# A change to a kernel

A Trainium2 kernel in raw Bass. Each change is traced through the code before it is run; then its result is given, and at the end why.

## The inputs

From the reference program:

~~~python
kernel_name = 'mk_lm_tower_d1_tok_ids1024_r4_4e2a29'
~~~

The reference program's inputs, by name, type and shape:

~~~text
x: int32 [4, 512]
L0_tok_weight: float32 [256, 50257]
L0_tok_bias: float32 [256]
L0_attn_x_r: float32 [1, 1, 256]
L0_attn_x_w: float32 [1, 1, 256]
L0_attn_x_k: float32 [1, 1, 256]
L0_attn_x_v: float32 [1, 1, 256]
L0_attn_x_a: float32 [1, 1, 256]
L0_attn_x_g: float32 [1, 1, 256]
L0_attn_w0: float32 [1, 1, 256]
L0_attn_w1: float32 [256, 64]
L0_attn_w2: float32 [64, 256]
L0_attn_a0: float32 [1, 1, 256]
L0_attn_a1: float32 [256, 64]
L0_attn_a2: float32 [64, 256]
L0_attn_v0: float32 [1, 1, 256]
L0_attn_v1: float32 [256, 32]
L0_attn_v2: float32 [32, 256]
L0_attn_g1: float32 [256, 128]
L0_attn_g2: float32 [128, 256]
L0_attn_k_k: float32 [1, 1, 256]
L0_attn_k_a: float32 [1, 1, 256]
L0_attn_r_k: float32 [4, 64]
L0_attn_Wr: float32 [256, 256]
L0_attn_Wk: float32 [256, 256]
L0_attn_Wv: float32 [256, 256]
L0_attn_Wo: float32 [256, 256]
L0_attn_ln_w: float32 [256]
L0_attn_ln_b: float32 [256]
L0_ffn_w_red: float32 [256, 16]
L0_ffn_wg: float32 [8, 16]
L0_ffn_W1: float32 [8, 256, 512]
L0_ffn_b1: float32 [8, 512]
L0_ffn_W2: float32 [8, 512, 256]
L0_ffn_b2: float32 [8, 256]
~~~

## The kernel

This version passes the check below. Parts that the changes do not touch are left out, as marked.

~~~python
import functools
from contextlib import ExitStack
import concourse.bass as bass
from concourse import mybir
F32 = mybir.dt.float32
U32 = mybir.dt.uint32
ALU = mybir.AluOpType
ACT = mybir.ActivationFunctionType
AX = mybir.AxisListType
B, T, C = 4, 512, 256
H, HS = 4, 64
L = 32
TILES = T // L
CH = 2
SLABS = TILES // CH
BLK = CH * B
NT = BLK * L
UN = CH * H
GR = 2 * H
SL = CH * L
E, HID, G = 8, 512, 16
HC = HID // 128
FT = 4
FN = FT * 128
ROUTE = """wgsq wgsum wgmax wginv lg2 topi topf count scan_t more start tiles end base passed start2 place place2 place3 owner owner2 esum score""".split()
SORTED = TILES + E - 1
PAIRS = (SORTED - 2) // 2
DECAY = -0.6065306597126334
LIFT, LN2 = 20, 0.6931471805599453
LN_EPS, GN_EPS, KEY_LEAST = 1e-5, 0.00064, 1e-24
ORDER = """Q.X0:0 F.xn:2 P.norm:1 O.red:-1 Q.T0:0 P.v:1 Q.X1:0 P.lv:1 Q.T1:0 P.lwa:1 F.xT:2 O.yn:-1 Q.X2:0 P.vga:1 F.xx:2 Q.T2:0
P.key:1 P.wup:1 Q.W0:0 O.zT:-1 P.lg:1 Q.X3:0 P.cum:1 P.vc:1 P.decay:1 Q.T3:0 P.rt:1 Q.A0:0 P.kP:1 P.ar:1 P.tokk:1
P.bP:1 Q.S0:0 P.k:2 P.M:1 F.stats:3 F.rstd:3 P.q:1 O.out:-1 Q.W1:0 P.g:1 O.add:-1 Q.A1:0 P.tokb:1 P.masks:1 Q.S1:0
O.sq:0 P.r:2""".split()
MIXES = ["x_k", "x_r", "x_v", "x_w", "x_a", "x_g"]
HEADED = ["k_k", "k_a", "a0"]
CONSTS = [("ident", 128), ("ones_bd", 128), ("tri", B * SL), ("within", 2 * L), ("pairs", L), ("eye", L), ("low", 4 * L), ("iota", E),
          ("before", 128), ("tile_rows", TILES), ("tile_no", SORTED), ("mixes", 2 * len(MIXES)), ("headed", 2 * len(HEADED)), ("r_k_of", H),
          ("ln_rows", 2 * C)]
def routed(step):
    return ROUTE.index(step) + 1
def turns():
    steps = [(step[:step.index(":")], int(step[step.index(":") + 1:])) for step in ORDER]
    least, most = min(ahead for _, ahead in steps), max(ahead for _, ahead in steps)
    for turn in range(-most, SLABS - least):
        for step, ahead in steps:
            if 0 <= turn + ahead < SLABS:
                yield step, turn + ahead
def build(nc, table, tokens, tok_bias, consts, W, w1, w2, a1, a2, v1, v2, g1, g2, w_red, wg, W1, b1, W2, b2, sorted_x, sorted_o, out):
    ctx = ExitStack()
    with ctx:
        def sem(name):
            return ctx.enter_context(nc.semaphore(name))
        at = [0]
        WORDS = 52000
        arena = ctx.enter_context(nc.sbuf_tensor("arena", [128, WORDS], F32))
        def carve(*dims):
            n = 1
            for d in dims:
                n *= d
            flat = arena[:, at[0]:at[0] + n]
            at[0] += n
            assert at[0] <= WORDS, at[0]
            if len(dims) == 1:
                return flat
            names = "abcdef"[:len(dims)]
            return flat.rearrange(f"p ({' '.join(names)}) -> p {' '.join(names)}",
                                  **{k: d for k, d in zip(names[:-1], dims[:-1])})
# ... lines 69 to 86 left out
        ident = cst["ident"]
# ... lines 88 to 121 left out
        esum, score = carve(TILES), carve(TILES)
        pickedT = carve(TILES * 128)
        wred_sb = carve(2, G)
        wg_sb, wgn, wgsq, wgT = carve(G), carve(G), carve(G), carve(E)
        wgs = carve(2)
        b2_sb = carve(C)
        W1_sb = carve(E * 2 * HID)
        W2_sb = carve(E * HC * C)
        b1_sb = carve(E * HID)
        ones_sb = carve(128)
        keep_e = carve(E * TILES)
        count, upto_t, start_t = carve(E, TILES), carve(E, TILES), carve(E, TILES)
        more, tiles_e, end_e, base_e = carve(E, TILES), carve(E), carve(E), carve(E)
        place_e, place_f = carve(TILES, E), carve(TILES)
        place = carve(TILES).bitcast(U32)
        passed, owner_f = carve(SORTED, E), carve(SORTED)
        owner = carve(SORTED).bitcast(U32)
        x_s = [carve(C) for _ in range(2)]
        x_sT = [carve(2, 128) for _ in range(2)]
        h_pre = [carve(HID) for _ in range(2)]
        h_act = [carve(HID) for _ in range(2)]
        hT = [carve(HC, 128) for _ in range(2)]
        o_s = [carve(C) for _ in range(2)]
        back = carve(TILES, C)
        ps = ctx.enter_context(nc.psum_tensor("ps", [128, 8, 512], F32))
        names = """route consts_in bias_in wk_in wr_in weights_in ids_in rows_in0 rows_in1 rows_in zeroed m_half w_half s_half biased res_ok stats1_ok
        mom1_ok sd1_ok rstd1_ok lessm_ok xn_ok xT_ps xT_carry xT_ok xx_ok mix_ok k_ps kk_ok sq_ok r_ps v_ps v_ok lv_ps lv_ok
        vd_ok lwa_ps la_ok vga_ps a_ok t1_ok vg_ok vs_ok v2_ok wup_ps sig_ok lg_ps g_ps g_ok cum_ps invp_ok nrm_ps nmax_ok
        lnk_ok key_ok rk_ok ar_ok rt_ps rt_ok kP_ok bP_ok tokk_ps tokk_ok tokb_ps tokb_ok vsum_ok vmean_ok vc_ok rtv_ok
        rtvb_ok m_ps nb_ok t0_ok u_ok x_ps x_ok t_ps t_ok w_ps w_ok sa_ps sa_ok s_ps y_ps s_ok0 s_sum s_ok1 ysq_ok yvar_ok
        lny_ok yrs_ok yn_ok yg_ok z_ok zT_ps zT_ok o_ps slab_ok ffn_in stats2_ok mom2_ok sd2_ok rstd2_ok xn2_ok xT2_ps xT2_ok
        red_ps red_ok wgsd_ok wgn_ok wgT_ps wgT_ok lg2_ps topv_ok onehot_ok dif_ok exp_ok picked_ok pT_ps pT_ok b2_ps b2_ok
        zero_ok cleared ffn_set wexp_in tot_ps place_u owner_u scattered xs_in0 xs_in1 xsT_ps xsT_ok h_ps pre_ok act_ok hT_ps
        hT_ok o2_ps o2_ok o_out0 o_out1 back_in0 back_in1 back_in2 back_in3 final_ok out_done""".split()
        s = {n: sem(n) for n in names}
        block = ctx.enter_context(nc.Block())
        def after(engine, name, n, most=None):
            if n > 0:
                engine.wait_ge(s[name], n if most is None else min(n, most))
        def quarter(b):
            return slice(L * b, L * b + L)
        def half(e):
            return slice(HS * e, HS * e + HS)
        def by_group(x):
            return x.rearrange("p (g c t) -> p g c t", g=GR, c=CH)
        def pair(x, h2):
            return x[:, h2 * NT:(h2 + 1) * NT]
        def chunk(x, h2, c):
            return x[:, h2 * NT + c * 128:h2 * NT + (c + 1) * 128]
        def flat(x):
            return x.rearrange("p a b -> p (a b)")
        def per_unit(x):
            return x.rearrange("p c (h i) -> p (c h) i", h=H)
        @block.sync
        def _(sp):
            sp.dma_start(bias_rows, tok_bias[:, :]).then_inc(s["bias_in"], 16)
            sp.dma_start(all_consts, consts[:, :]).then_inc(s["consts_in"], 16)
            sp.dma_start(w_sb["k"], W[1]).then_inc(s["wk_in"], 16)
            sp.dma_start(w_sb["r"], W[0]).then_inc(s["wr_in"], 16)
            sp.dma_start(w_sb["v"], W[2]).then_inc(s["weights_in"], 16)
            for dst, src in ((v1_sb, v1), (w1_sb, w1), (a1_sb, a1), (g1_sb, g1)):
                sp.dma_start(dst, src[:, :, :]).then_inc(s["weights_in"], 16)
            for dst, src, rows in ((w2_sb, w2, 65), (a2_sb, a2, 128), (v2_sb, v2, 33), (g2_sb, g2, 128)):
                sp.dma_start(dst[0:rows, :], src[:, :]).then_inc(s["weights_in"], 16)
            sp.dma_start(w_sb["o"], W[3]).then_inc(s["weights_in"], 16)
            sp.wait_ge(s["zero_ok"], 1)
            sp.dma_start(sorted_x.rearrange("(q p) c -> p q c", p=128),
                         zero_row.unsqueeze(1).broadcast_to([128, SORTED, C])).then_inc(s["cleared"], 16)
            sp.wait_ge(s["slab_ok"], SLABS)
            sp.dma_start(wred_sb, w_red[:, :, :]).then_inc(s["ffn_in"], 16)
            sp.dma_start(wg_sb[0:E, :], wg[:, :]).then_inc(s["ffn_in"], 16)
            sp.dma_start(b2_sb[0:E, :], b2[:, :]).then_inc(s["ffn_in"], 16)
            for e in range(E):
                sp.dma_start(W1_sb[:, e * 2 * HID:(e + 1) * 2 * HID], W1[e]).then_inc(s["wexp_in"], 16)
                sp.dma_start(W2_sb[:, e * HC * C:(e + 1) * HC * C], W2[e]).then_inc(s["wexp_in"], 16)
            sp.dma_start(b1_sb, b1[:, :]).then_inc(s["wexp_in"], 16)
            sp.wait_ge(s["scattered"], 16 * TILES)
            for q in range(2):
                sp.dma_start(x_s[q], sorted_x[q * 128:(q + 1) * 128, :]).then_inc(s[f"xs_in{q}"], 16)
            def load(q, b):
                sp.wait_ge(s["xsT_ps"], q - 1)
                sp.dma_start(x_s[b], sorted_x[bass.ds(q * 128, 128), :]).then_inc(s[f"xs_in{b}"], 16)
            def store(q, b):
                sp.wait_ge(s["o2_ok"], q + 1)
                sp.dma_start(sorted_o[bass.ds(q * 128, 128), :], o_s[b]).then_inc(s[f"o_out{b}"], 16)
            load(2, 0)
            load(3, 1)
            with sp.Fori(1, PAIRS) as j:
                for b in range(2):
                    load(2 * j + b + 2, b)
                    store(2 * j + b - 2, b)
            for q in range(2 * PAIRS, SORTED + 2):
                if q + 2 < SORTED:
                    load(q + 2, q % 2)
                store(q - 2, q % 2)
            for t in range(TILES):
                sp.wait_ge(s["final_ok"], t + 1)
                sp.dma_start(out[t], res[:, t, :]).then_inc(s["out_done"], 16)
            sp.wait_ge(s["out_done"], 16 * TILES)
        @block.gpsimd
        def _(pool):
            P = nc.gpsimd
            pool.dma_start(ids, tokens[:, :]).then_inc(s["ids_in"], 16)
            pool.wait_ge(s["ids_in"], 16)
            for t in range(TILES):
                pool.indirect_dma_start(out=res[:, t, :], out_offset=None, in_=table[:, :],
                                        in_offset=bass.IndirectOffsetOnAxis(ap=ids[:, t:t + 1], axis=0)
                                        ).then_inc(s[f"rows_in{t // CH}" if t < 2 * CH else "rows_in"], 16)
            pool.wait_ge(s["consts_in"], 16)
            pool.wait_ge(s["bias_in"], 16)
            def emit(step, i):
                n, par = i + 1, i % 2
                if step == "F.stats":
                    pool.wait_ge(s["biased"], n)
                    rows = res[:, i * CH:(i + 1) * CH, :]
                    P.tensor_tensor(rows, rows, bias_rows.unsqueeze(1).broadcast_to([128, CH, C]), ALU.add).then_inc(s["res_ok"], 1)
                elif step == "P.lv":
                    pool.wait_ge(s["v_ok"], n)
                    P.tensor_tensor(v2nd, v, v, ALU.subtract).then_inc(s["vd_ok"], 1)
                elif step == "P.vga":
                    pool.wait_ge(s["vg_ok"], n)
                    pool.wait_ge(s["vd_ok"], n)
                    P.tensor_tensor(v2nd, v2nd, vgate, ALU.mult).then_inc(s["vs_ok"], 1)
                    pool.wait_ge(s["vs_ok"], n)
                    P.tensor_tensor(v2nd, v2nd, v, ALU.add).then_inc(s["v2_ok"], 1)
                elif step == "P.g":
                    P.tensor_tensor(gw[par], gate, ln_w.unsqueeze(1).broadcast_to([128, CH, C]), ALU.mult)
                elif step == "P.vc":
                    pool.wait_ge(s["vmean_ok"], n)
                    P.tensor_tensor(per_unit(vc[par]), per_unit(v2nd), vmean.unsqueeze(2).broadcast_to([128, UN, HS]), ALU.subtract).then_inc(s["vc_ok"], 1)
                elif step == "P.q":
                    pool.wait_ge(s["rt_ok"], n)
                    P.tensor_tensor(per_unit(rtv), per_unit(v2nd), rt.unsqueeze(2).broadcast_to([128, UN, HS]), ALU.mult).then_inc(s["rtv_ok"], 1)
                    pool.wait_ge(s["rtv_ok"], n)
                    P.tensor_tensor(rtv, rtv, ln_b.unsqueeze(1).broadcast_to([128, CH, C]), ALU.add).then_inc(s["rtvb_ok"], 1)
                    pool.wait_ge(s["rtvb_ok"], n)
                    pool.wait_ge(s["g_ok"], n)
                    P.tensor_tensor(qg[par], rtv, gate, ALU.mult)
                elif step == "O.yn":
                    pool.wait_ge(s["yn_ok"], n)
                    P.tensor_tensor(yn, yn, gw[par], ALU.mult).then_inc(s["yg_ok"], 1)
                    pool.wait_ge(s["yg_ok"], n)
                    P.tensor_tensor(z, yn, qg[par], ALU.add).then_inc(s["z_ok"], 1)
            for step, i in turns():
                emit(step, i)
            pool.wait_ge(s["cleared"], 16)
            pool.wait_ge(s["place_u"], 1)
            pool.wait_ge(s["xn2_ok"], TILES)
            for t in range(TILES):
                pool.indirect_dma_start(out=sorted_x[:, :], out_offset=bass.IndirectOffsetOnAxis(ap=place[:, t:t + 1], axis=0),
                                        in_=xn2[:, t, :], in_offset=None).then_inc(s["scattered"], 16)
            for b in range(2):
                pool.wait_ge(s[f"o_out{b}"], 16 * ((SORTED + 1 - b) // 2))
            for t in range(TILES):
                pool.indirect_dma_start(out=back[:, t, :], out_offset=None, in_=sorted_o[:, :],
                                        in_offset=bass.IndirectOffsetOnAxis(ap=place[:, t:t + 1], axis=0)
                                        ).then_inc(s[f"back_in{t // FT}"], 16)
        @block.scalar
        def _(act):
            A = nc.scalar
# ... lines 282 to 284 left out
            def emit(step, i):
# ... lines 286 to 296 left out
                elif step == "F.xT":
                    after(act, "mix_ok", 6 * i)
                    A.copy(xT[:, :, 0, :], xT[:, :, CH, :]).then_inc(s["xT_carry"], 1)
                    act.wait_ge(s["xT_carry"], n)
                    act.wait_ge(s["xT_ps"], n)
                    A.copy(xT[:, :, 1:CH + 1, :], ps[:, 0, :].rearrange("p (a c t) -> p a c t", a=2, c=CH)).then_inc(s["xT_ok"], 1)
                elif step == "P.k":
                    act.wait_ge(s["k_ps"], n)
# ... lines 305 to 314 left out
                elif step == "P.v":
                    A.preload_act_table_set("sigmoid_and_others")
                    act.wait_ge(s["v_ps"], n)
                    A.copy(flat(v), ps[:, 3, :]).then_inc(s["v_ok"], 1)
                elif step == "P.lv":
                    act.wait_ge(s["lv_ps"], n)
                    A.copy(low_v[0:32, :], ps[0:32, 0, 0:NT]).then_inc(s["lv_ok"], 1)
                elif step == "P.lwa":
                    act.wait_ge(s["lwa_ps"], n)
                    A.activation(low_w[0:64, :], ps[0:64, 1, 0:NT], ACT.Tanh)
                    A.copy(low_a[64:128, :], ps[64:128, 1, 0:NT]).then_inc(s["la_ok"], 1)
                elif step == "P.vga":
                    act.wait_ge(s["vga_ps"], n)
# ... lines 328 to 342 left out
                elif step == "P.g":
                    act.wait_ge(s["g_ps"], n)
                    A.copy(flat(gate), ps[:, 0, :]).then_inc(s["g_ok"], 1)
                elif step == "P.decay":
                    act.wait_ge(s["cum_ps"], n)
# ... lines 348 to 359 left out
                elif step == "P.rt":
                    act.wait_ge(s["rt_ps"], n)
                    after(act, "rtv_ok", i)
                    A.copy(rt, ps[:, 1, 0:UN]).then_inc(s["rt_ok"], 1)
                elif step == "P.tokk":
                    act.wait_ge(s["tokk_ps"], n)
                    A.copy(flat(k_tok[par]), ps[:, 0, :]).then_inc(s["tokk_ok"], 1)
                elif step == "P.tokb":
                    act.wait_ge(s["tokb_ps"], n)
                    A.copy(flat(b_tok[par]), ps[:, 1, :]).then_inc(s["tokb_ok"], 1)
                elif step == "Q.W0":
                    act.wait_ge(s["w_ps"], 2 * i + 1)
                    A.copy(w_s, ps[:, 4, 0:C]).then_inc(s["w_ok"], 1)
                elif step == "Q.A0":
                    act.wait_ge(s["sa_ps"], 2 * i + 1)
                    A.copy(sa, ps[:, 4, C:2 * C]).then_inc(s["sa_ok"], 1)
                elif step == "Q.W1":
                    act.wait_ge(s["w_ps"], 2 * i + 2)
                    A.copy(w_s, ps[:, 4, 0:C]).then_inc(s["w_ok"], 1)
                elif step == "Q.A1":
                    act.wait_ge(s["sa_ps"], 2 * i + 2)
                    A.copy(sa, ps[:, 4, C:2 * C]).then_inc(s["sa_ok"], 1)
                elif step == "O.sq":
                    act.wait_ge(s["y_ps"], 2 * i + 2)
# ... lines 384 to 389 left out
                elif step == "O.zT":
                    act.wait_ge(s["zT_ps"], n)
                    A.copy(flat(zT), ps[:, 7, :]).then_inc(s["zT_ok"], 1)
            for step, i in turns():
                emit(step, i)
# ... lines 395 to 398 left out
            for t in range(0, TILES, FT):
                act.wait_ge(s["xT2_ps"], t // FT + 1)
                nc.scalar.copy(xT2[:, :, t * 128:(t + FT) * 128], ps[:, 2 * (t // FT % 2):2 * (t // FT % 2) + 2, :]).then_inc(s["xT2_ok"], 1)
            for t in range(TILES // FT):
                act.wait_ge(s["red_ps"], t + 1)
                nc.scalar.copy(red[0:G, t * FN:(t + 1) * FN], ps[0:G, 6 + t % 2, :]).then_inc(s["red_ok"], 1)
            act.wait_ge(s["dif_ok"], 1)
            nc.scalar.activation(ex, ex, ACT.Exp).then_inc(s["exp_ok"], 1)
            def copy_x(q, b):
                act.wait_ge(s["xsT_ps"], q + 1)
                if not isinstance(q, int) or q >= 2:
                    act.wait_ge(s["h_ps"], q - 1)
                nc.scalar.copy(x_sT[b], ps[:, b, 0:256].rearrange("p (a t) -> p a t", a=2)).then_inc(s["xsT_ok"], 1)
            def gelu_h(q, b):
                act.wait_ge(s["pre_ok"], q + 1)
                nc.scalar.activation(h_act[b], h_pre[b], ACT.Gelu).then_inc(s["act_ok"], 1)
            def copy_h(q, b):
                act.wait_ge(s["hT_ps"], q + 1)
                nc.scalar.copy(hT[b], ps[:, 4 + b, :].rearrange("p (a t) -> p a t", a=HC)).then_inc(s["hT_ok"], 1)
            def act_tile(q, b, more=2):
                copy_h(q, b)
                if more == 2:
                    copy_x(q + 2, b)
                if more:
                    gelu_h(q + 1, 1 - b)
            copy_x(0, 0)
            copy_x(1, 1)
            gelu_h(0, 0)
            act_tile(0, 0)
            act_tile(1, 1)
            with act.Fori(1, PAIRS) as j:
                for b in range(2):
                    act_tile(2 * j + b, b)
            for q in range(2 * PAIRS, SORTED):
                act_tile(q, q % 2, min(2, SORTED - 1 - q))
        @block.vector
        def _(dve):
            V = nc.vector
            V.memset(zero_row, 0.0).then_inc(s["zero_ok"], 1)
            V.memset(eps_ln, LN_EPS)
            V.memset(eps_gn, GN_EPS)
# ... lines 440 to 450 left out
            dve.wait_ge(s["consts_in"], 16)
            V.tensor_scalar(less_k_a, head_of["k_a"], -1.0, 1.0, ALU.mult, ALU.add).then_inc(s["zeroed"], 1)
            dve.wait_ge(s["bias_in"], 16)
            state_by = state.rearrange("p (b e) h i -> p e b (h i)", e=2)
            ps_state = ps[:, 6:8, 0:C].rearrange("p e (b x) -> p e b x", b=2)
            def mixed(j):
                for p in range(2):
                    last = V.scalar_tensor_tensor(out=mix[j % 3][:, p, :], in0=xx[:, p].rearrange("p b t -> p (b t)"),
                                                  scalar=mixed_by[MIXES[j]][:, p:p + 1],
                                                  in1=xT[:, p, 1:CH + 1, :].rearrange("p c t -> p (c t)"),
                                                  op0=ALU.mult, op1=ALU.add)
                return last
            def emit(step, i):
                n, par = i + 1, i % 2
                t_m, u_m = tu[par][:, 0], tu[par][:, 1]
                if step == "F.stats":
                    dve.wait_ge(*((s["rows_in"], 16 * (TILES - 2 * CH)) if i > 1 else (s[f"rows_in{i}"], 16 * CH)))
                    V.tensor_tensor(xn, res[:, i * CH:(i + 1) * CH, :], bias_rows.unsqueeze(1).broadcast_to([128, CH, C]), ALU.add).then_inc(s["biased"], 1)
                    dve.wait_ge(s["biased"], n)
                    for c in range(CH):
# ... lines 471 to 518 left out
                elif step == "P.vc":
                    dve.wait_ge(s["v2_ok"], n)
                    V.reduce_sum(vsum, per_unit(v2nd), axis=AX.X).then_inc(s["vsum_ok"], 1)
                    dve.wait_ge(s["vsum_ok"], n)
                    V.tensor_scalar(vmean, vsum, 1.0 / HS, None, ALU.mult).then_inc(s["vmean_ok"], 1)
# ... lines 524 to 609 left out
            dve.wait_ge(s["route"], routed("wgsq"))
            V.reduce_sum(wgs[0:E, 0:1], wgsq[0:E, :], axis=AX.X).then_inc(s["route"], 1)
            dve.wait_ge(s["sd2_ok"], 1)
            V.reciprocal(rstd, stdev).then_inc(s["rstd2_ok"], 1)
# ... lines 614 to 638 left out
            V.tensor_tensor(onehot, cst["iota"].unsqueeze(1).broadcast_to([128, TILES, E]),
                            topf[:, :, 0:1].broadcast_to([128, TILES, E]), ALU.is_equal).then_inc(s["onehot_ok"], 1)
            dve.wait_ge(s["ffn_set"], 2)
            dve.wait_ge(s["tot_ps"], 1)
            V.tensor_copy(count, ps[:, 4, 128:256].rearrange("p (t e) -> p e t", e=E)).then_inc(s["route"], 1)
            dve.wait_ge(s["route"], routed("count"))
            V.tensor_tensor_scan(upto_t.rearrange("p e t -> p (e t)"), keep_e, count.rearrange("p e t -> p (e t)"), 0.0,
                                 ALU.mult, ALU.add).then_inc(s["route"], 1)
            dve.wait_ge(s["route"], routed("scan_t"))
            V.tensor_tensor(more, cst["tile_rows"].unsqueeze(1).broadcast_to([128, E, TILES]),
                            upto_t[:, :, TILES - 1:TILES].broadcast_to([128, E, TILES]), ALU.is_lt).then_inc(s["route"], 1)
            V.tensor_tensor(start_t, upto_t, count, ALU.subtract).then_inc(s["route"], 1)
            dve.wait_ge(s["route"], routed("more"))
            V.reduce_sum(tiles_e, more, axis=AX.X).then_inc(s["route"], 1)
            dve.wait_ge(s["route"], routed("tiles"))
            V.tensor_tensor_scan(end_e, ones_sb[:, 0:E], tiles_e, 0.0, ALU.mult, ALU.add).then_inc(s["route"], 1)
            dve.wait_ge(s["route"], routed("end"))
            V.tensor_tensor(base_e, end_e, tiles_e, ALU.subtract).then_inc(s["route"], 1)
            V.tensor_tensor(passed, end_e.unsqueeze(1).broadcast_to([128, SORTED, E]),
                            cst["tile_no"].unsqueeze(2).broadcast_to([128, SORTED, E]), ALU.is_le).then_inc(s["route"], 1)
            dve.wait_ge(s["route"], routed("base"))
            V.scalar_tensor_tensor(out=start_t, in0=base_e.unsqueeze(2).broadcast_to([128, E, TILES]), scalar=128.0, in1=start_t,
                                   op0=ALU.mult, op1=ALU.add).then_inc(s["route"], 1)
            dve.wait_ge(s["route"], routed("start2"))
            V.tensor_tensor(place_e, ps[:, 4, 0:128].rearrange("p (t e) -> p t e", e=E), start_t.rearrange("p e t -> p t e"),
                            ALU.add).then_inc(s["route"], 1)
            dve.wait_ge(s["route"], routed("place"))
            V.tensor_tensor(place_e, place_e, onehot, ALU.mult).then_inc(s["route"], 1)
            dve.wait_ge(s["route"], routed("place2"))
            V.reduce_sum(place_f, place_e, axis=AX.X).then_inc(s["route"], 1)
            dve.wait_ge(s["route"], routed("place3"))
            V.tensor_copy(place, place_f).then_inc(s["place_u"], 1)
            dve.wait_ge(s["route"], routed("passed"))
            V.reduce_sum(owner_f, passed, axis=AX.X).then_inc(s["route"], 1)
            dve.wait_ge(s["route"], routed("owner"))
            V.tensor_scalar(owner_f, owner_f, float(E - 1), None, ALU.min).then_inc(s["route"], 1)
            dve.wait_ge(s["route"], routed("owner2"))
            V.tensor_copy(owner, owner_f).then_inc(s["owner_u"], 1)
            dve.wait_ge(s["exp_ok"], 1)
            V.reduce_sum(esum, ex, axis=AX.X).then_inc(s["route"], 1)
            dve.wait_ge(s["route"], routed("esum"))
            V.reciprocal(score, esum).then_inc(s["route"], 1)
            dve.wait_ge(s["route"], routed("score"))
            dve.wait_ge(s["onehot_ok"], 1)
            V.tensor_tensor(picked, onehot, score.unsqueeze(2).broadcast_to([128, TILES, E]), ALU.mult).then_inc(s["picked_ok"], 1)
            dve.wait_ge(s["picked_ok"], 1)
            for t in range(0, TILES, FT):
                dve.wait_ge(s["pT_ps"], t // FT + 1)
                V.tensor_copy(pickedT[0:E, t * 128:(t + FT) * 128], ps[0:E, 6, :]).then_inc(s["pT_ok"], 1)
            for t in range(TILES):
                dve.wait_ge(s["b2_ps"], t + 1)
                V.tensor_tensor(res[:, t, :], ps[:, 4 + t % 2, 0:C], res[:, t, :], ALU.add).then_inc(s["b2_ok"], 1)
            def pre(q, b):
                e = dve.value_load(owner[0:1, bass.ds(q, 1)], min_val=0, max_val=E - 1)
                dve.wait_ge(s["h_ps"], q + 1)
                V.tensor_tensor(h_pre[b], ps[:, 2 + b, :], b1_sb[:, bass.ds(e * HID, HID)], ALU.add).then_inc(s["pre_ok"], 1)
            def result(q, b):
                dve.wait_ge(s["o2_ps"], q + 1)
                if not isinstance(q, int) or q >= 2:
                    dve.wait_ge(s[f"o_out{b}"], 16 * (q // 2) if isinstance(q, int) else (q - b) * 8)
                V.tensor_copy(o_s[b], ps[:, 6 + b, 0:C]).then_inc(s["o2_ok"], 1)
            dve.wait_ge(s["wexp_in"], 16 * (2 * E + 1))
            dve.wait_ge(s["owner_u"], 1)
            pre(0, 0)
            pre(1, 1)
            result(0, 0)
            pre(2, 0)
            result(1, 1)
            with dve.Fori(1, PAIRS) as j:
                for b in range(2):
                    q = 2 * j + b
                    pre(q + 1, 1 - b)
                    result(q, b)
            for q in range(2 * PAIRS, SORTED):
                if q + 1 < SORTED:
                    pre(q + 1, 1 - q % 2)
                result(q, q % 2)
            for t in range(TILES):
                dve.wait_ge(s[f"back_in{t // FT}"], 16 * FT)
                V.scalar_tensor_tensor(out=res[:, t, :], in0=back[:, t, :], scalar=score[:, t:t + 1], in1=res[:, t, :],
                                       op0=ALU.mult, op1=ALU.add).then_inc(s["final_ok"], 1)
        @block.tensor
        def _(pe):
# ... lines 722 to 726 left out
            def headed(w, src, bank):
                for h2 in range(2):
                    for kt in range(2):
                        last = mul(pair(ps[:, bank, :], h2), w[:, kt, h2 * 128:(h2 + 1) * 128], src[:, kt, :], start=kt == 0, stop=kt == 1)
                return last
            def by_token(w, src, bank):
                for c in range(CH):
                    for kt in range(2):
                        last = mul(ps[:, bank, c * C:(c + 1) * C], src[:, kt, c * 128:(c + 1) * 128], w[:, kt, :], start=kt == 0, stop=kt == 1)
                return last
            def up_by_token(w, src, bank, rows):
                for c in range(CH):
                    last = mul(ps[:, bank, c * C:(c + 1) * C], src[0:rows, c * 128:(c + 1) * 128], w[0:rows, :], start=True, stop=True)
                return last
            def to_tokens(src, bank):
                for c in range(CH):
                    for h2 in range(2):
                        last = nc.tensor.transpose(ps[:, bank, c * C + h2 * 128:c * C + (h2 + 1) * 128], chunk(src, h2, c), ident)
                return last
# ... lines 746 to 1063 left out
            pe.wait_ge(s["wgn_ok"], 1)
            nc.tensor.transpose(ps[0:G, 4, 0:E], wgn[0:E, :], ident[0:E, 0:E]).then_inc(s["wgT_ps"], 1)
            pe.wait_ge(s["wgT_ok"], 1)
            pe.wait_ge(s["red_ok"], TILES // FT)
# ... lines 1068 to 1072 left out
            mm(ps[:, 4, 0:128], cst["before"], onehot.rearrange("p t e -> p (t e)"), start=True, stop=True)
            mm(ps[:, 4, 128:256], ones_sb, onehot.rearrange("p t e -> p (t e)"), start=True, stop=True).then_inc(s["tot_ps"], 1)
            pe.wait_ge(s["route"], routed("place"))
            pe.wait_ge(s["picked_ok"], 1)
# ... lines 1077 to 1082 left out
            for t in range(TILES):
                pe.wait_ge(s["pT_ok"], t // FT + 1)
                if t >= 2:
                    pe.wait_ge(s["b2_ok"], t - 1)
                mm(ps[:, 4 + t % 2, 0:C], pickedT[0:E, t * 128:(t + 1) * 128], b2_sb[0:E, :], start=True, stop=True).then_inc(s["b2_ps"], 1)
            pe.wait_ge(s["b2_ok"], TILES)
            pe.wait_ge(s["wexp_in"], 16 * (2 * E + 1))
            def up_x(q, b):
                pe.wait_ge(s[f"xs_in{b}"], 16 * (q // 2 + 1) if isinstance(q, int) else (q - b) * 8 + 16)
                if not isinstance(q, int) or q >= 2:
                    pe.wait_ge(s["xsT_ok"], q - 1)
                for p in range(2):
                    last = nc.tensor.transpose(ps[:, b, p * 128:(p + 1) * 128], x_s[b][:, p * 128:(p + 1) * 128], ident)
                last.then_inc(s["xsT_ps"], 1)
            def owner_of(q):
                return pe.value_load(owner[0:1, bass.ds(q, 1)], min_val=0, max_val=E - 1)
            def up_h(q, b, e):
                pe.wait_ge(s["xsT_ok"], q + 1)
                if not isinstance(q, int) or q >= 2:
                    pe.wait_ge(s["pre_ok"], q - 1)
                for p in range(2):
                    last = mm(ps[:, 2 + b, :], x_sT[b][:, p, :], W1_sb[:, bass.ds(e * (2 * HID) + p * HID, HID)], start=p == 0, stop=p == 1)
                last.then_inc(s["h_ps"], 1)
            def turn_h(q, b):
                pe.wait_ge(s["act_ok"], q + 1)
                if not isinstance(q, int) or q >= 2:
                    pe.wait_ge(s["hT_ok"], q - 1)
                for m in range(HC):
                    last = nc.tensor.transpose(ps[:, 4 + b, m * 128:(m + 1) * 128], h_act[b][:, m * 128:(m + 1) * 128], ident)
                last.then_inc(s["hT_ps"], 1)
            def down_h(q, b):
                e = owner_of(q)
                pe.wait_ge(s["hT_ok"], q + 1)
                if not isinstance(q, int) or q >= 2:
                    pe.wait_ge(s["o2_ok"], q - 1)
                for m in range(HC):
                    last = mm(ps[:, 6 + b, 0:C], hT[b][:, m, :], W2_sb[:, bass.ds(e * (HC * C) + m * C, C)], start=m == 0, stop=m == HC - 1)
                last.then_inc(s["o2_ps"], 1)
            pe.wait_ge(s["owner_u"], 1)
            def pe_tile(q, b, more=2):
                if more:
                    e = owner_of(q + 1)
                turn_h(q, b)
                if more:
                    up_h(q + 1, 1 - b, e)
                if more == 2:
                    up_x(q + 2, b)
                down_h(q, b)
            up_x(0, 0)
            up_x(1, 1)
            up_h(0, 0, owner_of(0))
            pe_tile(0, 0)
            pe_tile(1, 1)
            with pe.Fori(1, PAIRS) as j:
                for b in range(2):
                    pe_tile(2 * j + b, b)
            for q in range(2 * PAIRS, SORTED):
                pe_tile(q, q % 2, min(2, SORTED - 1 - q))
def kernel(**inputs):
    import numpy as np
    import concourse.bacc as bacc
    from concourse.bass_utils import run_bass_kernel_spmd
    a = {name: np.asarray(value) for name, value in inputs.items()}
    P = "L0_attn_"
    def two(w):
        return np.ascontiguousarray(w.reshape(2, 128, -1).transpose(1, 0, 2))
    row = np.arange(128)
    t = row % L
    col = np.arange(L)
    pos = np.arange(B * SL)
    heads, none = a[P + "r_k"], np.zeros((HS, 1), np.float32)
    f = np.float32
    bd64 = (row[:, None] // 64 == row[None, :] // 64).astype(f)
    strict = (t[:, None] < col[None, :]).astype(f)
    low = [((t[:, None] // w == col[None, :] // w) & (t[:, None] % w >= w // 2) & (col[None, :] % w < w // 2)).astype(f)
           for w in (4, 8, 16, 32)]
    made = {
        "ident": np.eye(128, dtype=f), "ones_bd": bd64,
        "tri": ((row[:, None] // L == pos[None, :] % 128 // L) & (t[:, None] <= pos[None, :] % L + L * (pos[None, :] // 128))).astype(f),
        "within": np.concatenate([strict, (t[:, None] <= col[None, :]).astype(f)], axis=1),
        "pairs": strict * (t[:, None] // 2 == col[None, :] // 2).astype(f),
        "eye": (t[:, None] == col[None, :]).astype(f),
        "low": np.concatenate(low, axis=1),
        "before": (row[:, None] < row[None, :]).astype(f),
        "tile_rows": np.broadcast_to(128 * np.arange(TILES, dtype=f), (128, TILES)),
        "tile_no": np.broadcast_to(np.arange(SORTED, dtype=f), (128, SORTED)),
        "iota": np.broadcast_to(np.arange(E, dtype=f), (128, E)),
        "mixes": np.concatenate([a[P + v].reshape(2, 128).T for v in MIXES], axis=1),
        "headed": np.concatenate([a[P + v].reshape(2, 128).T for v in HEADED], axis=1),
        "r_k_of": np.concatenate([np.block([[heads[2 * h2][:, None], none], [none, heads[2 * h2 + 1][:, None]]]) for h2 in range(2)], axis=1),
        "ln_rows": np.broadcast_to(np.concatenate([a[P + "ln_w"], a[P + "ln_b"]]), (128, 2 * C)),
    }
    arrays = {
        "table": np.ascontiguousarray(a["L0_tok_weight"].T),
        "tokens": np.ascontiguousarray(a["x"].reshape(B, TILES, L).transpose(0, 2, 1).reshape(128, TILES)).view(np.uint32),
        "tok_bias": np.ascontiguousarray(np.broadcast_to(a["L0_tok_bias"], (128, C))),
        "consts": np.ascontiguousarray(np.concatenate([made[name] for name, _ in CONSTS], axis=1)),
        "W": np.stack([two(a[P + "W" + c]) for c in "rkvo"]),
        "w1": two(a[P + "w1"]), "w2": np.concatenate([a[P + "w2"], a[P + "w0"].reshape(1, C)], axis=0),
        "a1": two(a[P + "a1"]), "a2": np.concatenate([a[P + "a2"]] * 2, axis=0),
        "v1": two(a[P + "v1"]), "v2": np.concatenate([a[P + "v2"], a[P + "v0"].reshape(1, C)], axis=0), "g1": two(a[P + "g1"]), "g2": a[P + "g2"],
        "w_red": two(a["L0_ffn_w_red"]), "wg": a["L0_ffn_wg"],
        "W1": np.ascontiguousarray(a["L0_ffn_W1"].reshape(E, 2, 128, HID).transpose(0, 2, 1, 3)),
        "b1": np.ascontiguousarray(np.broadcast_to(a["L0_ffn_b1"].reshape(1, E * HID), (128, E * HID))),
        "W2": np.ascontiguousarray(a["L0_ffn_W2"].reshape(E, HC, 128, C).transpose(0, 2, 1, 3)),
        "b2": a["L0_ffn_b2"],
    }
    arrays = {name: np.ascontiguousarray(value) for name, value in arrays.items()}
    nc = bacc.Bacc("TRN2", target_bir_lowering=False, num_devices=1)
    args = [nc.dram_tensor(name, value.shape, mybir.dt.from_np(value.dtype), kind="ExternalInput").ap()
            for name, value in arrays.items()]
    args += [nc.dram_tensor(name, (SORTED * 128, C), F32, kind="Internal").ap() for name in ("sorted_x", "sorted_o")]
    args.append(nc.dram_tensor("out", (TILES, 128, C), F32, kind="ExternalOutput").ap())
    build(nc, *args)
    got = run_bass_kernel_spmd(nc, [arrays], core_ids=[0]).results[0]["out"]
    return np.ascontiguousarray(np.asarray(got).reshape(TILES, B, L, C).transpose(1, 0, 2, 3).reshape(B, T, C))
~~~

## The check

Each version is built for the chip and then run in the instruction-level simulator with its race detector on. The run must end, and the outputs must be finite and agree with the reference within bounds. A version can fail by a data race, a semaphore race, a deadlock, NaN or inf, wrong values, a read of memory that it has not written, or a refusal by the build. The simulator fills memory that was never written with NaN and refuses most reads of bytes that still belong to an earlier tile.

## Change 1, to the kernel above

~~~diff
--- before.py
+++ after.py
@@ -22,9 +22,9 @@
 HC = HID // 128
 FT = 4
 FN = FT * 128
+WB = 3
 ROUTE = """wgsq wgsum wgmax wginv lg2 topi topf count scan_t more start tiles end base passed start2 place place2 place3 owner owner2 esum score""".split()
 SORTED = TILES + E - 1
-PAIRS = (SORTED - 2) // 2
 DECAY = -0.6065306597126334
 LIFT, LN2 = 20, 0.6931471805599453
 LN_EPS, GN_EPS, KEY_LEAST = 1e-5, 0.00064, 1e-24
@@ -46,7 +46,7 @@
         for step, ahead in steps:
             if 0 <= turn + ahead < SLABS:
                 yield step, turn + ahead
-def build(nc, table, tokens, tok_bias, consts, W, w1, w2, a1, a2, v1, v2, g1, g2, w_red, wg, W1, b1, W2, b2, sorted_x, sorted_o, out):
+def build(nc, table, tokens, tok_bias, consts, W, w1, w2, a1, a2, v1, v2, g1, g2, w_red, wg, W1, W2, b2, sorted_x, sorted_o, out):
     ctx = ExitStack()
     with ctx:
         def sem(name):
@@ -125,9 +125,8 @@
         wg_sb, wgn, wgsq, wgT = carve(G), carve(G), carve(G), carve(E)
         wgs = carve(2)
         b2_sb = carve(C)
-        W1_sb = carve(E * 2 * HID)
+        W1_s = [carve(2 * HID + HC) for _ in range(WB)]
         W2_sb = carve(E * HC * C)
-        b1_sb = carve(E * HID)
         ones_sb = carve(128)
         keep_e = carve(E * TILES)
         count, upto_t, start_t = carve(E, TILES), carve(E, TILES), carve(E, TILES)
@@ -138,8 +137,7 @@
         owner = carve(SORTED).bitcast(U32)
         x_s = [carve(C) for _ in range(2)]
         x_sT = [carve(2, 128) for _ in range(2)]
-        h_pre = [carve(HID) for _ in range(2)]
-        h_act = [carve(HID) for _ in range(2)]
+        h_pre = [carve(HC, 128) for _ in range(2)]
         hT = [carve(HC, 128) for _ in range(2)]
         o_s = [carve(C) for _ in range(2)]
         back = carve(TILES, C)
@@ -151,8 +149,8 @@
         rtvb_ok m_ps nb_ok t0_ok u_ok x_ps x_ok t_ps t_ok w_ps w_ok sa_ps sa_ok s_ps y_ps s_ok0 s_sum s_ok1 ysq_ok yvar_ok
         lny_ok yrs_ok yn_ok yg_ok z_ok zT_ps zT_ok o_ps slab_ok ffn_in stats2_ok mom2_ok sd2_ok rstd2_ok xn2_ok xT2_ps xT2_ok
         red_ps red_ok wgsd_ok wgn_ok wgT_ps wgT_ok lg2_ps topv_ok onehot_ok dif_ok exp_ok picked_ok pT_ps pT_ok b2_ps b2_ok
-        zero_ok cleared ffn_set wexp_in tot_ps place_u owner_u scattered xs_in0 xs_in1 xsT_ps xsT_ok h_ps pre_ok act_ok hT_ps
-        hT_ok o2_ps o2_ok o_out0 o_out1 back_in0 back_in1 back_in2 back_in3 final_ok out_done""".split()
+        zero_ok cleared ffn_set wexp_in tot_ps place_u owner_u scattered xs_in0 xs_in1 xsT_ps xsT_ok h_ps pre_ok act_ok w1_in0 w1_in1 w1_in2
+        o2_ps o2_ok o_out0 o_out1 back_in0 back_in1 back_in2 back_in3 final_ok out_done""".split()
         s = {n: sem(n) for n in names}
         block = ctx.enter_context(nc.Block())
         def after(engine, name, n, most=None):
@@ -192,28 +190,34 @@
             sp.dma_start(wg_sb[0:E, :], wg[:, :]).then_inc(s["ffn_in"], 16)
             sp.dma_start(b2_sb[0:E, :], b2[:, :]).then_inc(s["ffn_in"], 16)
             for e in range(E):
-                sp.dma_start(W1_sb[:, e * 2 * HID:(e + 1) * 2 * HID], W1[e]).then_inc(s["wexp_in"], 16)
                 sp.dma_start(W2_sb[:, e * HC * C:(e + 1) * HC * C], W2[e]).then_inc(s["wexp_in"], 16)
-            sp.dma_start(b1_sb, b1[:, :]).then_inc(s["wexp_in"], 16)
+            def load_w(q):
+                if q >= WB:
+                    sp.wait_ge(s["pre_ok"], q - WB + 1)
+                e = sp.value_load(owner[0:1, q:q + 1], min_val=0, max_val=E - 1)
+                sp.dma_start(W1_s[q % WB], W1[bass.ds(e, 1)].rearrange("e p x -> (e p) x")).then_inc(s[f"w1_in{q % WB}"], 16)
+            def load_x(q):
+                if q >= 2:
+                    sp.wait_ge(s["xsT_ps"], q - 1)
+                sp.dma_start(x_s[q % 2], sorted_x[q * 128:(q + 1) * 128, :]).then_inc(s[f"xs_in{q % 2}"], 16)
+            sp.wait_ge(s["owner_u"], 1)
+            for q in range(WB):
+                load_w(q)
             sp.wait_ge(s["scattered"], 16 * TILES)
-            for q in range(2):
-                sp.dma_start(x_s[q], sorted_x[q * 128:(q + 1) * 128, :]).then_inc(s[f"xs_in{q}"], 16)
-            def load(q, b):
-                sp.wait_ge(s["xsT_ps"], q - 1)
-                sp.dma_start(x_s[b], sorted_x[bass.ds(q * 128, 128), :]).then_inc(s[f"xs_in{b}"], 16)
-            def store(q, b):
+            load_x(0)
+            load_x(1)
+            load_x(2)
+            load_x(3)
+            for q in range(SORTED):
+                if q + 1 + WB < SORTED and q:
+                    load_w(q + 1 + WB)
+                elif not q:
+                    load_w(WB)
+                    load_w(WB + 1)
+                if q + 4 < SORTED:
+                    load_x(q + 4)
                 sp.wait_ge(s["o2_ok"], q + 1)
-                sp.dma_start(sorted_o[bass.ds(q * 128, 128), :], o_s[b]).then_inc(s[f"o_out{b}"], 16)
-            load(2, 0)
-            load(3, 1)
-            with sp.Fori(1, PAIRS) as j:
-                for b in range(2):
-                    load(2 * j + b + 2, b)
-                    store(2 * j + b - 2, b)
-            for q in range(2 * PAIRS, SORTED + 2):
-                if q + 2 < SORTED:
-                    load(q + 2, q % 2)
-                store(q - 2, q % 2)
+                sp.dma_start(sorted_o[q * 128:(q + 1) * 128, :], o_s[q % 2]).then_inc(s[f"o_out{q % 2}"], 16)
             for t in range(TILES):
                 sp.wait_ge(s["final_ok"], t + 1)
                 sp.dma_start(out[t], res[:, t, :]).then_inc(s["out_done"], 16)
@@ -404,33 +408,23 @@
                 nc.scalar.copy(red[0:G, t * FN:(t + 1) * FN], ps[0:G, 6 + t % 2, :]).then_inc(s["red_ok"], 1)
             act.wait_ge(s["dif_ok"], 1)
             nc.scalar.activation(ex, ex, ACT.Exp).then_inc(s["exp_ok"], 1)
-            def copy_x(q, b):
+            def copy_x(q):
+                b = q % 2
                 act.wait_ge(s["xsT_ps"], q + 1)
-                if not isinstance(q, int) or q >= 2:
+                if q >= 2:
                     act.wait_ge(s["h_ps"], q - 1)
                 nc.scalar.copy(x_sT[b], ps[:, b, 0:256].rearrange("p (a t) -> p a t", a=2)).then_inc(s["xsT_ok"], 1)
-            def gelu_h(q, b):
+            def gelu_h(q):
                 act.wait_ge(s["pre_ok"], q + 1)
-                nc.scalar.activation(h_act[b], h_pre[b], ACT.Gelu).then_inc(s["act_ok"], 1)
-            def copy_h(q, b):
-                act.wait_ge(s["hT_ps"], q + 1)
-                nc.scalar.copy(hT[b], ps[:, 4 + b, :].rearrange("p (a t) -> p a t", a=HC)).then_inc(s["hT_ok"], 1)
-            def act_tile(q, b, more=2):
-                copy_h(q, b)
-                if more == 2:
-                    copy_x(q + 2, b)
-                if more:
-                    gelu_h(q + 1, 1 - b)
-            copy_x(0, 0)
-            copy_x(1, 1)
-            gelu_h(0, 0)
-            act_tile(0, 0)
-            act_tile(1, 1)
-            with act.Fori(1, PAIRS) as j:
-                for b in range(2):
-                    act_tile(2 * j + b, b)
-            for q in range(2 * PAIRS, SORTED):
-                act_tile(q, q % 2, min(2, SORTED - 1 - q))
+                nc.scalar.activation(hT[q % 2], h_pre[q % 2], ACT.Gelu).then_inc(s["act_ok"], 1)
+            copy_x(0)
+            copy_x(1)
+            gelu_h(0)
+            for q in range(SORTED):
+                if q + 2 < SORTED:
+                    copy_x(q + 2)
+                if q + 1 < SORTED:
+                    gelu_h(q + 1)
         @block.vector
         def _(dve):
             V = nc.vector
@@ -688,31 +682,22 @@
             for t in range(TILES):
                 dve.wait_ge(s["b2_ps"], t + 1)
                 V.tensor_tensor(res[:, t, :], ps[:, 4 + t % 2, 0:C], res[:, t, :], ALU.add).then_inc(s["b2_ok"], 1)
-            def pre(q, b):
-                e = dve.value_load(owner[0:1, bass.ds(q, 1)], min_val=0, max_val=E - 1)
+            def pre(q):
+                b = q % 2
                 dve.wait_ge(s["h_ps"], q + 1)
-                V.tensor_tensor(h_pre[b], ps[:, 2 + b, :], b1_sb[:, bass.ds(e * HID, HID)], ALU.add).then_inc(s["pre_ok"], 1)
-            def result(q, b):
+                V.tensor_tensor(h_pre[b], ps[:, 2 + b, :].rearrange("p (m t) -> p m t", m=HC),
+                                W1_s[q % WB][:, 2 * HID:2 * HID + HC].unsqueeze(2).broadcast_to([128, HC, 128]), ALU.add).then_inc(s["pre_ok"], 1)
+            def result(q):
+                b = q % 2
                 dve.wait_ge(s["o2_ps"], q + 1)
-                if not isinstance(q, int) or q >= 2:
-                    dve.wait_ge(s[f"o_out{b}"], 16 * (q // 2) if isinstance(q, int) else (q - b) * 8)
+                if q >= 2:
+                    dve.wait_ge(s[f"o_out{b}"], 16 * (q // 2))
                 V.tensor_copy(o_s[b], ps[:, 6 + b, 0:C]).then_inc(s["o2_ok"], 1)
-            dve.wait_ge(s["wexp_in"], 16 * (2 * E + 1))
-            dve.wait_ge(s["owner_u"], 1)
-            pre(0, 0)
-            pre(1, 1)
-            result(0, 0)
-            pre(2, 0)
-            result(1, 1)
-            with dve.Fori(1, PAIRS) as j:
-                for b in range(2):
-                    q = 2 * j + b
-                    pre(q + 1, 1 - b)
-                    result(q, b)
-            for q in range(2 * PAIRS, SORTED):
+            pre(0)
+            for q in range(SORTED):
                 if q + 1 < SORTED:
-                    pre(q + 1, 1 - q % 2)
-                result(q, q % 2)
+                    pre(q + 1)
+                result(q)
             for t in range(TILES):
                 dve.wait_ge(s[f"back_in{t // FT}"], 16 * FT)
                 V.scalar_tensor_tensor(out=res[:, t, :], in0=back[:, t, :], scalar=score[:, t:t + 1], in1=res[:, t, :],
@@ -1086,58 +1071,45 @@
                     pe.wait_ge(s["b2_ok"], t - 1)
                 mm(ps[:, 4 + t % 2, 0:C], pickedT[0:E, t * 128:(t + 1) * 128], b2_sb[0:E, :], start=True, stop=True).then_inc(s["b2_ps"], 1)
             pe.wait_ge(s["b2_ok"], TILES)
-            pe.wait_ge(s["wexp_in"], 16 * (2 * E + 1))
-            def up_x(q, b):
-                pe.wait_ge(s[f"xs_in{b}"], 16 * (q // 2 + 1) if isinstance(q, int) else (q - b) * 8 + 16)
-                if not isinstance(q, int) or q >= 2:
+            pe.wait_ge(s["wexp_in"], 16 * E)
+            def up_x(q):
+                b = q % 2
+                pe.wait_ge(s[f"xs_in{b}"], 16 * (q // 2 + 1))
+                if q >= 2:
                     pe.wait_ge(s["xsT_ok"], q - 1)
                 for p in range(2):
                     last = nc.tensor.transpose(ps[:, b, p * 128:(p + 1) * 128], x_s[b][:, p * 128:(p + 1) * 128], ident)
                 last.then_inc(s["xsT_ps"], 1)
-            def owner_of(q):
-                return pe.value_load(owner[0:1, bass.ds(q, 1)], min_val=0, max_val=E - 1)
-            def up_h(q, b, e):
+            def up_h(q):
+                b = q % 2
+                pe.wait_ge(s[f"w1_in{q % WB}"], 16 * (q // WB + 1))
                 pe.wait_ge(s["xsT_ok"], q + 1)
-                if not isinstance(q, int) or q >= 2:
+                if q >= 2:
                     pe.wait_ge(s["pre_ok"], q - 1)
-                for p in range(2):
-                    last = mm(ps[:, 2 + b, :], x_sT[b][:, p, :], W1_sb[:, bass.ds(e * (2 * HID) + p * HID, HID)], start=p == 0, stop=p == 1)
+                for m in range(HC):
+                    for p in range(2):
+                        last = mm(ps[:, 2 + b, m * 128:(m + 1) * 128], W1_s[q % WB][:, p * HID + m * 128:p * HID + (m + 1) * 128], x_sT[b][:, p, :],
+                                  start=p == 0, stop=p == 1)
                 last.then_inc(s["h_ps"], 1)
-            def turn_h(q, b):
+            def down_h(q):
+                b = q % 2
+                e = pe.value_load(owner[0:1, q:q + 1], min_val=0, max_val=E - 1)
                 pe.wait_ge(s["act_ok"], q + 1)
-                if not isinstance(q, int) or q >= 2:
-                    pe.wait_ge(s["hT_ok"], q - 1)
-                for m in range(HC):
-                    last = nc.tensor.transpose(ps[:, 4 + b, m * 128:(m + 1) * 128], h_act[b][:, m * 128:(m + 1) * 128], ident)
-                last.then_inc(s["hT_ps"], 1)
-            def down_h(q, b):
-                e = owner_of(q)
-                pe.wait_ge(s["hT_ok"], q + 1)
-                if not isinstance(q, int) or q >= 2:
+                if q >= 2:
                     pe.wait_ge(s["o2_ok"], q - 1)
                 for m in range(HC):
                     last = mm(ps[:, 6 + b, 0:C], hT[b][:, m, :], W2_sb[:, bass.ds(e * (HC * C) + m * C, C)], start=m == 0, stop=m == HC - 1)
                 last.then_inc(s["o2_ps"], 1)
             pe.wait_ge(s["owner_u"], 1)
-            def pe_tile(q, b, more=2):
-                if more:
-                    e = owner_of(q + 1)
-                turn_h(q, b)
-                if more:
-                    up_h(q + 1, 1 - b, e)
-                if more == 2:
-                    up_x(q + 2, b)
-                down_h(q, b)
-            up_x(0, 0)
-            up_x(1, 1)
-            up_h(0, 0, owner_of(0))
-            pe_tile(0, 0)
-            pe_tile(1, 1)
-            with pe.Fori(1, PAIRS) as j:
-                for b in range(2):
-                    pe_tile(2 * j + b, b)
-            for q in range(2 * PAIRS, SORTED):
-                pe_tile(q, q % 2, min(2, SORTED - 1 - q))
+            up_x(0)
+            up_x(1)
+            up_h(0)
+            for q in range(SORTED):
+                if q + 1 < SORTED:
+                    up_h(q + 1)
+                if q + 2 < SORTED:
+                    up_x(q + 2)
+                down_h(q)
 def kernel(**inputs):
     import numpy as np
     import concourse.bacc as bacc
@@ -1182,8 +1154,8 @@
         "a1": two(a[P + "a1"]), "a2": np.concatenate([a[P + "a2"]] * 2, axis=0),
         "v1": two(a[P + "v1"]), "v2": np.concatenate([a[P + "v2"], a[P + "v0"].reshape(1, C)], axis=0), "g1": two(a[P + "g1"]), "g2": a[P + "g2"],
         "w_red": two(a["L0_ffn_w_red"]), "wg": a["L0_ffn_wg"],
-        "W1": np.ascontiguousarray(a["L0_ffn_W1"].reshape(E, 2, 128, HID).transpose(0, 2, 1, 3)),
-        "b1": np.ascontiguousarray(np.broadcast_to(a["L0_ffn_b1"].reshape(1, E * HID), (128, E * HID))),
+        "W1": np.concatenate([a["L0_ffn_W1"].reshape(E, 2, 128, HID).transpose(0, 2, 1, 3).reshape(E, 128, 2 * HID),
+                              a["L0_ffn_b1"].reshape(E, HC, 128).transpose(0, 2, 1)], axis=2),
         "W2": np.ascontiguousarray(a["L0_ffn_W2"].reshape(E, HC, 128, C).transpose(0, 2, 1, 3)),
         "b2": a["L0_ffn_b2"],
     }
~~~

### Trace

1. The diff, hunk by hunk.
 - `WB = 3` arrives and `PAIRS` goes. `build` loses the argument `b1`.
 - SBUF: `W1_sb` (8192 words) and `b1_sb` (4096) go. `W1_s`, three slots of 1028 words, arrives. `h_act` goes, and `h_pre` becomes [128, 4, 128].
 - Semaphores: `hT_ps` and `hT_ok` go; `w1_in0..2` arrive.
 - SP: only W2 counts on `wexp_in`. `load_w` and `load_x` are unrolled; stores to `sorted_o` are static.
 - ACT: `copy_h` goes, and `gelu_h` writes `hT` directly.
 - DVE: `pre` adds a per-partition bias broadcast over tokens. Its waits on `wexp_in` and `owner_u` and its owner load go.
 - PE: `turn_h` goes. `up_h` swaps operands and writes bank 2+b in four column groups. Banks 4 and 5 leave the expert loop.
 - Host: W1 and b1 are concatenated along the last axis; array `b1` goes.

2. Arguments. The arrays run `... "w_red", "wg", "W1", "W2", "b2"`, then `sorted_x, sorted_o, out`. The new signature has `wg, W1, W2, b2, sorted_x, sorted_o, out`, so every positional argument still lines up.

3. Does the W1 layout match its use? W1 reshapes to (8, 128, 1024) with column kt*512+hid, and b1 becomes (8, 128, 4) with entry [p, m] = b1[m*128+p]. The concatenation is (8, 128, 1028), equal to `2 * HID + HC`. `W1[bass.ds(e, 1)]` is [1, 128, 1028]; the merge `(e p)` has one outer row and gives [128, 1028], the shape of the slot. The host and device shapes agree.

4. The arithmetic. `up_h` takes lhsT = `W1_s[..][:, p * HID + m * 128 : ...]` (K = channel, M = hidden) and rhs = `x_sT[b][:, p, :]` (N = tokens). The product is hidden by token, at columns m*128..m*128+127. The bias of hidden m*128+partition is at column 1024+m, which `pre` broadcasts along tokens. `down_h` reads `hT[b][:, m, :]` as K = hidden, M = token against W2 chunk m. That is the orientation the deleted transposes used to make, so the values match.

5. Do four accumulation groups in one bank hurt each other? By the Trainium skill's PSUM page, a starting matmul clears written bits over the whole bank and quadrants, but not the data. Group m finishes both of its matmuls before m+1 starts, so nothing later accumulates onto a cleared group. Each bank holds 4*128 = 512 fp32, exactly 2 KiB.

6. Operands. `pre` has one PSUM input and one SBUF input with a zero step, and an fp32 SBUF output. Both inputs are [128, 4, 128]. ACT reads and writes [128, 4, 128] in SBUF. Every matmul goes from SBUF to PSUM. No memory rule is broken.

7. W1 slot reuse. `load_w(q)` waits `pre_ok >= q - 2`, so `pre(q-3)` has read the bias; it had waited `h_ps >= q-2`, so PE had finished the weights of q-3. For q=3 the wait is 1, for q=4 it is 2, for q=22 it is 20. Both readers are covered.

8. DVE lost its `wexp_in` wait: is the bias landed when `pre` reads it? `up_h` waits `w1_in{q % WB}` at 16*(q//3+1), and `pre(q)` waits `h_ps >= q + 1`. Slot 0 for q=0, 3, 21 waits 16, 32, 128, matching its eight loads. Two loads of one slot are never in flight together, because `load_w(q+3)` needs `pre(q)`. No partial DMA count can satisfy the wait.

9. SP reads `owner` after `sp.wait_ge(s["owner_u"], 1)`, and DVE increments that on the writing copy. PE keeps its own wait before the loop. DVE no longer reads `owner` as a register.

10. `hT` has two slots and its old `hT_ps` wait is gone. Can `gelu_h(q)` overwrite what `down_h(q-2)` still reads? `gelu_h(q)` waits `pre_ok >= q + 1`. On DVE, `pre(q)` follows `result(q-2)`, which waited `o2_ps >= q - 1`, the completion of `down_h(q-2)`. For q=2, `pre(2)` comes in trip 1, after `result(0)`. For q=22, after `result(20)`. The wait in `result` closes it.

11. `h_pre` reuse: `pre(q)` against `gelu_h(q-2)`. The same `o2_ps >= q - 1` applies, and `down_h(q-2)` waited `act_ok >= q - 1`. Ordered.

12. `x_sT`: `copy_x(q)` waits `h_ps >= q - 1`, the end of `up_h(q-2)`. `x_s`: `load_x(q)` waits `xsT_ps >= q - 1`. `o_s`: `result(q)` waits `o_out{b} >= 16 * (q // 2)`, every earlier store of that slot. The Pool totals are 12*16 and 11*16 for 23 tiles, as stored.

13. Banks. 0/1: `up_x(q)` waits `xsT_ok >= q - 1`. 2/3: `up_h(q)` waits `pre_ok >= q - 1`. 6/7: `down_h(q)` waits `o2_ok >= q - 1`. Entry to the loop keeps `pe.wait_ge(s["b2_ok"], TILES)`, which follows the DVE reads of bank 6. PE's printed `red_ok` wait covers ACT's reads of 6 and 7. Earlier users of 0 to 3 lie partly in left out lines; the first writes to those banks stay behind the same entry wait.

14. Deadlock, first trips. SP issues W 0-2 and x 0, 1, then waits `xsT_ps` 1 and 2 for x 2, 3; PE meets them with `up_x(0)` and `up_x(1)`. Trip 0: W3 needs `pre_ok` 1, W4 needs 2. `pre(1)` follows `pre(0)` directly and needs `up_h(1)`, whose W1 is loaded. x4 needs `up_x(2)`, whose x2 is loaded. Then store 0 needs `result(0)`, through `gelu_h(0)` and `down_h(0)`.

15. Middle trip k=10. W14 waits `pre_ok >= 12`, thus `pre(11)`, which follows `result(9)`; that needs store 7, issued in trip 7. `up_h(11)` needs W11 and x11, both issued in trip 7. x14 waits `xsT_ps >= 13`, thus `up_x(12)`, whose load went out in trip 8. PE's `down_h(10)` needs `gelu_h(10)`, from ACT's trip 9. ACT's `copy_x(12)` needs `up_x(12)`, which PE issues before `down_h(10)`. No cycle.

16. End. At k=18 the last W and x are both 22; `q + 4 < 23` fails from 19 on. PE's last trip runs only `down_h(22)`, ACT's last gelu is 22, and DVE's last is `result(22)`. Every tile is loaded and stored once.

17. W2: `wexp_in` receives eight increments of 16, and PE waits `16 * E` = 128 before the loop. Full count only.

18. Space shrinks by over 9000 words. Later carves move down; whether the left out lines 88-121 reuse addresses cannot be seen. Whether they or other unseen lines name `W1_sb` is also unseen. The SP value load with a register DRAM offset uses the call PE and DVE already made.

19. Weighing. Nothing printed fails. The riskiest new access is the direct gelu write into `hT`, closed by `dve.wait_ge(s["o2_ps"], q + 1)` of tile q-2 ahead of `pre(q)`. A shifted carve stays a small unseen risk. The forecast is a pass.

Verdict before the run: it passes the check (chance of passing: 88 in 100).

### Result

The version passed the check. It also gave the right result on a Trainium2 chip.

## Why change 1 passed

A near version failed with a data race:

~~~text
RaceCondition: Single-core race (core 0)
WRITE(arena) without proper synchronization with prior op READ(arena) which is DVE instruction #579, but this WRITE is only synchronized with DVE instructions through #578. The current op is SDMA packets on HWDGE queue of SP (qSPDynamicHW) engines 0,1,2,3,4,5,6,7,8,9,10,11,12,13,14,15 (#33 on engine 0).
Prior Instruction I-2604 : DVE TensorTensor wait:S[h_ps]>=1 out=[dt.float32@arena_set+33078:[[52000, 128], [1, 512]]] in=[dt.float32@ps_set+1024:[[4096, 128], [1, 512]], dt.float32@arena_set+20620:[[52000, 128], [1, 4], [0, 128]]] op=AluOpType.add  update:S[pre_ok]++1
[cut]
~~~

From that version to this one:

~~~diff
--- before.py
+++ after.py
@@ -194,5 +194,5 @@
             def load_w(q):
                 if q >= WB:
-                    sp.wait_ge(s["h_ps"], q - WB + 1)
+                    sp.wait_ge(s["pre_ok"], q - WB + 1)
                 e = sp.value_load(owner[0:1, q:q + 1], min_val=0, max_val=E - 1)
                 sp.dma_start(W1_s[q % WB], W1[bass.ds(e, 1)].rearrange("e p x -> (e p) x")).then_inc(s[f"w1_in{q % WB}"], 16)
~~~

The place that the near version broke is the reuse of a `W1_s` slot. The slot now has two readers on different engines: PE reads the weight columns in `up_h`, and DVE reads the last four columns in `pre` as the bias. `load_w(q)` refills it under `sp.wait_ge(s["pre_ok"], q - WB + 1)`. For q=3 that is `pre_ok` at 1, so `pre(0)` has finished. Since `pre(0)` itself waited `h_ps` at 1, PE's reads are covered too.

The near version waited on `h_ps`, which PE's matmul raises before `pre` has read the bias. The message shows that pair. The earlier op is a DVE TensorTensor with `wait:S[h_ps]>=1`, reading `ps_set+1024` (bank 2) and `arena_set+20620` with `[1, 4], [0, 128]`, the broadcast bias, and it updates `pre_ok`. The later op is an SP DMA write ordered only through DVE #578, one short of #579. By the code this is `pre(0)` against `load_w(3)`, the first refill of slot 0.

The rule comes from the message and the code: a refill must be ordered after every engine's read of the slot, and here `pre_ok` marks that, since `pre` itself waited on `h_ps`.

The trace in hindsight. The forecast was right. Step 7 decided it: it named both readers, "so `pre(q-3)` has read the bias", and followed `h_ps` back to PE, which is the distinction the near version lost. Recounted: waits 1, 2 and 20 for q=3, 4 and 22; 23 tiles; eight loads of slot 0; 128 on `wexp_in`. Step 19 ranked the direct gelu write into `hT` as riskiest; its closing chain holds, while the near version's race was at the slot of step 7. Step 18 on shifted carves and remaining names, and the earlier users of banks 0 to 3 in step 13, rested on left-out lines; the pass settles both for the simulator, and the chip run gave the right result.

To carry over. When a streamed weight slot also carries data that a second engine reads later, check that the refill's wait covers the last reader's completion as well as the first consumer's.
